# A change to a kernel

A Trainium2 kernel in raw Bass. Each change is traced through the code before it is run; then its result is given, and at the end why.

## The inputs

From the reference program:

~~~python
kernel_name = 'mk_decoder_postln_d1_seqx_r4_4f60dd'
~~~

The reference program's inputs, by name, type and shape:

~~~text
x: float32 [4, 512, 256]
ctx_1024: float32 [4, 512, 256]
L0_attn_q_w: float32 [256, 256]
L0_attn_k_w: float32 [256, 256]
L0_attn_v_w: float32 [256, 256]
L0_attn_b_w: float32 [4, 256]
L0_attn_convq_w: float32 [256, 4]
L0_attn_convk_w: float32 [256, 4]
L0_attn_convv_w: float32 [256, 4]
L0_attn_fir_s: float32 [4, 64, 3]
L0_attn_fir_l: float32 [4, 64, 31]
L0_attn_fir_wd: float32 [4, 64, 64]
L0_attn_g1_w: float32 [512, 316]
L0_attn_g1_b: float32 [512]
L0_attn_g2_w: float32 [20, 512]
L0_attn_g2_b: float32 [20]
L0_attn_value_bias: float32 [4]
L0_attn_log_temp: float32 [4]
L0_attn_floor_logit: float32 [4]
L0_attn_onorm_w: float32 [64]
L0_attn_o_w: float32 [256, 256]
L0_xattn_Wq: float32 [256, 256]
L0_xattn_bq: float32 [256]
L0_xattn_Wk: float32 [256, 256]
L0_xattn_bk: float32 [256]
L0_xattn_Wv: float32 [256, 256]
L0_xattn_bv: float32 [256]
L0_xattn_Wo: float32 [256, 256]
L0_xattn_bo: float32 [256]
L0_ffn_w_gate: int32 [768, 256]
L0_ffn_w_up: int32 [768, 256]
L0_ffn_w_down: int32 [256, 768]
~~~

## The kernel

This version passes the check below. Parts that the changes do not touch are left out, as marked.

~~~python
from contextlib import ExitStack
import numpy as np
import concourse.bass as bass
from concourse import mybir
F32 = mybir.dt.float32
I32 = mybir.dt.int32
BF16 = mybir.dt.bfloat16
ALU = mybir.AluOpType
ACT = mybir.ActivationFunctionType
AX = mybir.AxisListType
P = 128
B, L, D = 4, 512, 256
H, DK = 4, 64
KT = D // P
TT = L // P
# ... lines 16 to 19 left out
GH = 2 * D
NG = 5
HID = 768
MF = HID // P
XH, XD = 16, 16
TOPK = 6
PIECE = 8
NPIECE = D // PIECE
# ... lines 28 to 33 stand in the diff
    c["ident"] = np.eye(P)
    row, col = i[:, None] % DK, i[None, :] % DK
# ... lines 36 to 40 left out
    lev = np.zeros((P, LEVELS - 1, DK // 2))
    for k in range(1, LEVELS):
# ... lines 43 to 49 stand in the diff
    c["select"] = sel
    t = np.arange(HALF)
    f = np.arange(P)
    dft, inv = np.zeros((HALF, 4, P)), np.zeros((P, 4, HALF))
# ... lines 54 to 59 left out
    c["dft"] = dft.reshape(2, P, 4 * P).transpose(1, 0, 2).reshape(P, -1)
    c["idft"] = inv.reshape(P, -1)
    z = np.ones((P, 2, XH)); z[0, 0] = 0.0
    c["not_dc"] = z.reshape(P, -1)
    c["is_dc"] = (1.0 - z).reshape(P, -1)
# ... lines 65 to 71 stand in the diff
    def at(self, rnd, k):
        return rnd * self.n + (self.base + k)
    def two_before(self, rnd):
        return rnd * self.n + (self.base - self.n)
def carve(arena, sizes, at=0):
# ... lines 77 to 110 left out
def layer(nc, dr, out):
    ctx = ExitStack()
    with ctx:
        def sb(name, shape, dt=F32):
            return ctx.enter_context(nc.sbuf_tensor(name, shape, dt))
        def signals(stage, names, free, pair=False):
            return {n: Signal(nc.alloc_semaphore(name=f"{n}_{stage}"), k, (k * pair + 1) if n in free else 0)
# ... lines 118 to 120 left out
        banks = ctx.enter_context(nc.psum_tensor("bank", [P, 8, 512], F32))
        bank = [banks[:, i, :] for i in range(8)]
# ... lines 123 to 125 left out
        arena = sb("arena", [P, 30624])
        v_tiles = v_win[:, :, :].rearrange("p (t two) c -> p t two c", two=2)
        const_shapes = {n: a.shape[1] for n, a in shape_constants().items() if n not in LATE_CONST}
        const = {n: sb("c_" + n, [P, w]) for n, w in const_shapes.items()}
# ... lines 130 to 140 stand in the diff
        wg = as_bf16(late["wg"])
        wd = ffn[0].bitcast(BF16)[:, 0:MF * D].rearrange("p (k n) -> p k n", k=MF)
        stats = sb("stats", [P, BT, NG, 3, H])
        unused = sb("unused", [P, 2, DK])
        def stat_of(b, n, s):
# ... lines 146 to 159 stand in the diff
        xkv_b = sb("xkv_b", [1, 2 * D])
        xo_b = sb("xo_b", [P, D])
        g2_bias = sb("g2_bias", [P, NG * H])
        gate_par = sb("gate_par", [P, 3, H])
# ... lines 164 to 169 left out
        late_loaded = Signal(ctx.enter_context(nc.semaphore("late_loaded")), 0)
# ... lines 171 to 177 left out
        s1 = signals(1, {
# ... lines 179 to 184 left out
        with nc.Block() as block:
            @block.sync
            def _(sp):
                for n in free_1:
                    sp.sem_inc(s1[n].sem, s1[n].base)
                def load_xT(u, b):
                    sp.dma_start(A1[u]["xT"], dr["xT"][b].rearrange("(k p) t -> p k t", p=P))\
                        .then_inc(s1[f"xT_in{u}"].sem, 16)
                def load(dst, src):
                    sp.dma_start(dst, src).then_inc(loaded.sem, 16)
                    n_loads[0] += 1
                load_xT(0, 0)
                sp.dma_start(qkv_w[:], dr["qkv_wT"].rearrange("(k p) n -> p k n", p=P)).then_inc(first_loaded.sem, 16)
                sp.dma_start(conv_w[:], dr["conv_w"].rearrange("(m p) j -> p m j", p=P)).then_inc(first_loaded.sem, 16)
# ... lines 199 to 212 stand in the diff
                load(xq_b[:], dr["xq_b"].rearrange("(a n) -> a n", a=1))
                load(xkv_b[:], dr["xkv_b"].rearrange("(a n) -> a n", a=1))
                load(xo_b[:], dr["xo_b"].partition_broadcast(P))
                load(g2_bias[:], dr["g2_b"].partition_broadcast(P))
                load(gate_par[:, :, :].rearrange("p a h -> p (a h)"), dr["gate_par"].partition_broadcast(P))
                with sp.Fori(1, B // 2) as pair:
                    for u in range(2):
                        sp.wait_ge(s1["proj"].sem, s1["proj"].two_before(pair * 2 + u))
                        load_xT(u, pair * 2 + u)
            @block.tensor
            def _(pe):
                pair_bank = lambda u, m: bank[2 * u + m]
                def project(u, b):
                    pe.wait_ge(s1[f"xT_in{u}"].sem, s1[f"xT_in{u}"].at(pair, 16))
                    pe.wait_ge(s1["sh_out"].sem, s1["sh_out"].two_before(b))
                    for m in range(KT):
                        for k in range(KT):
                            i = nc.tensor.matmul(pair_bank(u, m)[:], qkv_w[:, k, (m + 4) * P:(m + 5) * P], A1[u]["xT"][:, k, :],
                                                 start=(k == 0), stop=(k == KT - 1))
                        i.then_inc(s1["proj"].sem, 1)
                def turn_v(u, b):
                    pe.wait_ge(s1["silu"].sem, s1["silu"].at(b, 2))
                    for w in range(4):
                        pe.wait_ge(s1["v_out"].sem, s1["v_out"].at(b - 1, w + 1))
# ... lines 237 to 241 left out
                        i.then_inc(s1["v_turned"].sem, 1)
                def turn_short(u, b):
                    pe.wait_ge(s1["sh_conv"].sem, s1["sh_conv"].at(b, 6))
                    for i2 in range(2):
                        for t in range(2):
                            for k in range(KT):
                                i = nc.tensor.transpose(pair_bank(u, i2)[:, t * D + k * P:t * D + (k + 1) * P],
# ... lines 249 to 255 stand in the diff
                    project(1, b1)
# ... lines 257 to 261 left out
            def _(act):
                a = nc.scalar.activation
                act.wait_ge(first_loaded.sem, 16 * 4)
                def taps_last(u, b):
                    for m in range(KT):
                        act.wait_ge(s1["proj"].sem, s1["proj"].at(b, m + 1))
                        a(A1[u]["acc"][:, m, :], bank[2 * u + m][:], ACT.Copy, scale=conv_w[:, m + 4, CONV_K - 1:CONV_K])\
                            .then_inc(s1["tap_last"].sem, 1)
                def silus(u, b):
                    for m in range(KT):
                        act.wait_ge(s1["conv"].sem, s1["conv"].at(b, 3 * m + 3))
# ... lines 273 to 278 left out
                def short_out(u, b):
                    for i2 in range(2):
                        act.wait_ge(s1["sh_turned"].sem, s1["sh_turned"].at(b, i2 + 1))
                        nc.scalar.copy(short[:, bass.ds(b * TT + 2 * i2, 2), :],
                                       bank[2 * u + i2][:].rearrange("p (t c) -> p t c", t=2)).then_inc(s1["sh_out"].sem, 1)
# ... lines 284 to 294 left out
                a(inv_temp[:], gate_par[:, 1, :], ACT.Exp, scale=-1.0).then_inc(ready.sem, 1)
                a(floor[:], gate_par[:, 2, :], ACT.Tanh, scale=0.5).then_inc(ready.sem, 1)
            @block.vector
            def _(dve):
# ... lines 299 to 305 stand in the diff
                            if j == 1:
                                dve.wait_ge(s1["tap_last"].sem, s1["tap_last"].at(b, m + 1))
                            else:
                                dve.wait_ge(s1["conv"].sem, s1["conv"].at(b, 3 * m + j - 1))
                            tap_one(nc, A1[u]["acc"][:, m, :], bank[2 * u + m], m + 4, j).then_inc(s1["conv"].sem, 1)
                def short_conv(u, b):
                    dve.wait_ge(s1["silu"].sem, s1["silu"].at(b, 2))
                    for k in range(KT):
                        for j in range(FIR_S):
                            src = A1[u]["vT"][:, k, DK - j:DK - j + L]
                            w = short_w[:, k, FIR_S - 1 - j:FIR_S - j]
                            if j == 0:
                                dve.wait_ge(s1["sh_out"].sem, s1["sh_out"].two_before(b))
                                v.tensor_scalar(A1[u]["sh"][:, k, :], src, w, None, ALU.mult).then_inc(s1["sh_conv"].sem, 1)
                                continue
                            dve.wait_ge(s1["sh_conv"].sem, s1["sh_conv"].at(b, FIR_S * k + j))
# ... lines 322 to 331 left out
                v.tensor_copy(inv_temp5[:], over_last(inv_temp[:], NG)).then_inc(ready.sem, 1)
                v.tensor_scalar(floor[:], floor[:], 0.5, 0.5, ALU.mult, ALU.add).then_inc(ready.sem, 1)
                dve.wait_ge(ready.sem, 4)
                v.tensor_scalar(keep[:], floor[:], -4.0, 1.0, ALU.mult, ALU.add).then_inc(ready.sem, 1)
                g2b = g2_bias[:].rearrange("p (h g) -> p h g", g=NG)
                v.tensor_tensor(g2b[:, :, NG - 1], g2b[:, :, NG - 1], gate_par[:, 0, :], ALU.add).then_inc(ready.sem, 1)
            @block.gpsimd
            def _(pool):
                g = nc.gpsimd
# ... lines 341 to 346 stand in the diff
        filtered = arena[:, 0:WL].rearrange("p (f t c) -> p f t c", f=2, c=D)
        SHORT, DELTA, PLAIN, WIDE, LONG = range(NG)
        TOEP = 2 * DK * PIECE
        toep = [arena[:, WL + i * TOEP:WL + (i + 1) * TOEP].rearrange("p (f c) -> p f c", c=PIECE) for i in range(TOEP_BUFS)]
        A2 = carve(arena, {
            "xT": (KT, L), "kq": (2, 4, L), "k_tok": (2, TT, D), "v_sc": (TT, D),
            "above": (TT, 2, KT, DK), "cross": (TT, 2, KT, DK), "atT": (TT, 2, KT, P), "X": (TT, 2, KT, DK),
            "XT": (TT, 2, P), "Z": (2, 2, 4, DK // 2), "full": (TT, 2, KT, P),
            "S": (2, KT, P), "ss": (32,), "ks": (16,), "C": (16,), "root": (TT, H), "rn": (2, 2 * TT, H), "th": (16,),
            "v_piece": (2, PIECE, B * NJ), "fir_s": (4, DK)},
# ... lines 357 to 359 left out
        A2["sq"] = A2["XT"].rearrange("p t e c -> p (t e c)").rearrange("p (k c) -> p k c", k=KT)
        k_sq = A2["above"].rearrange("p t e k c -> p (t e k c)")
        kq_of = lambda b: A2["kq"][:, b % 2, :, :]
        kT_of, qT_of = (lambda b: kq_of(b)[:, 0:KT, :]), (lambda b: kq_of(b)[:, KT:2 * KT, :])
# ... lines 364 to 370 stand in the diff
            "x_turned": 10, "xt_out": 12, "end_mm": 6, "full_out": 6, "ks_mm": 3, "r_out": 3,
            "u_mm": 4, "u_out": 4, "s_mm": 3, "s_out": 3, "o_mm": 4, "o_out": 4, "early_sq": 32, "corner": 0,
            "v_copied": 1, "fir_mm": 1, "windows_out": 1, "turn_mm": 1, "fir_out": 1}, ())
        toep_in = [ctx.enter_context(nc.semaphore(f"toep_in{i}")) for i in range(TOEP_BUFS)]
# ... lines 375 to 380 stand in the diff
        zw_pair = lambda th: banks[:, zw_first[th]:zw_first[th] + 2, 0:P]
        turn_bank = lambda th: bank[6 + th]
# ... lines 383 to 395 left out
        with nc.Block() as block:
# ... lines 397 to 399 left out
                    sp.dma_start(A2["xT"], dr["xT"][b].rearrange("(k p) t -> p k t", p=P)).then_inc(s2["xT_in"].sem, 16)
# ... lines 401 to 413 left out
                sp.wait_ge(s2["beta_mm"].sem, 1)
# ... lines 415 to 419 left out
                        sp.wait_ge(s2["beta_mm"].sem, s2["beta_mm"].at(b + 1, 1))
# ... lines 421 to 424 left out
            def _(pe):
                mm = nc.tensor.matmul
                def narrow(dst, stationary, moving):
                    for c in (0, DK):
                        i = mm(dst[c:c + DK, :], stationary[:, c:c + DK], moving, start=True, stop=True)
                    return i
                def project(b, m):
                    if m == 0:
                        pe.wait_ge(s2["xT_in"].sem, s2["xT_in"].at(b, 16))
                    if m >= 2:
                        pe.wait_ge(s2["conv"].sem, s2["conv"].at(b, 3 * (m - 1)))
                    elif b:
                        pe.wait_ge(s2["attn_out"].sem, s2["attn_out"].at(b - 1, 4))
                    for k in range(KT):
                        i = mm(proj_bank(m)[:], qkv_w[:, k, m * P:(m + 1) * P], A2["xT"][:, k, :],
                               start=(k == 0), stop=(k == KT - 1))
# ... lines 441 to 451 stand in the diff
                    if n:
                        pe.wait_ge(s2["windows_out"].sem, n)
                    behind = n if first else n - 1
                    if behind > 0:
                        pe.wait_ge(s2["fir_out"].sem, behind)
                    for c in range(PIECE):
                        i = mm(bank[FIR_BANK][32 * (c % 4):32 * (c % 4) + 32, (c // 4) * P:(c // 4 + 1) * P],
                               A2["v_piece"][:, n % 2, c, :], toep[n % TOEP_BUFS][:, :, c], start=True, stop=True)
                    i.then_inc(s2["fir_mm"].sem, 1)
                    if not first:
                        to_tokens(n - 1)
# ... lines 463 to 471 left out
                def turn_k(b):
                    pe.wait_ge(s2["silu"].sem, s2["silu"].at(b, 2))
                    if b:
                        pe.wait_ge(s2["xt_out"].sem, s2["xt_out"].at(b - 1, 12))
                    for i2 in range(2):
                        for t in range(2):
                            for k in range(KT):
                                i = nc.tensor.transpose(turn_bank(i2)[:, t * D + k * P:t * D + (k + 1) * P],
                                                        kT_of(b)[:, k, (2 * i2 + t) * P:(2 * i2 + t + 1) * P], ident[:])
                        i.then_inc(s2["k_turned"].sem, 1)
                def q_norms(b):
                    pe.wait_ge(s2["squares"].sem, s2["squares"].at(b, 2))
# ... lines 484 to 492 stand in the diff
                        pe.wait_ge(s2["full_out"].sem, s2["full_out"].at(b - 1, 6))
# ... lines 494 to 498 left out
                def gram(b, th):
                    pe.wait_ge(s2["kT_out"].sem, s2["kT_out"].at(b, th + 1))
                    if th == 0:
                        pe.wait_ge(s2["ss_eps"].sem, s2["ss_eps"].at(b, 1))
# ... lines 503 to 521 left out
                        pe.wait_ge(s2["silu"].sem, s2["silu"].at(b, 4))
# ... lines 523 to 526 left out
                            pe.wait_ge(s2["beta_th"].sem, s2["beta_th"].at(b, 1))
# ... lines 528 to 602 left out
                def inverse(b, more):
# ... lines 604 to 616 left out
                    blocks_back(b, 1)
                    if more:
# ... lines 619 to 624 stand in the diff
                        i = mm(bank[KS_BANK][:, p * P:(p + 1) * P], kT_of(b)[:, p, t * P:(t + 1) * P], A2["S"][:, t % 2, p, :],
                               start=True, stop=True)
                    i.then_inc(s2["ks_mm"].sem, 1)
                def updates(b, t, more):
# ... lines 629 to 631 left out
                    else:
                        pe.wait_ge(s2["v_scaled"].sem, s2["v_scaled"].at(b, 1))
                        pe.wait_ge(s2["full_out"].sem, s2["full_out"].at(b, 6))
                        if more:
                            pe.wait_ge(s2["beta_th"].sem, s2["beta_th"].at(b + 1, 1))
# ... lines 637 to 665 left out
                def recurrence(b, more):
# ... lines 667 to 672 left out
                    if more:
                        pe.wait_ge(s2["conv"].sem, s2["conv"].at(b + 1, 12))
                    filter_piece(piece[0], first=True)
# ... lines 676 to 681 stand in the diff
                    filter_piece(piece[3])
# ... lines 683 to 700 left out
                    outputs(b, 3)
# ... lines 702 to 712 stand in the diff
                to_tokens(OPENING - 1)
# ... lines 714 to 720 left out
            def _(act):
# ... lines 722 to 729 left out
                def tap_last(b, m):
                    act.wait_ge(s2["proj"].sem, s2["proj"].at(b, m + 1))
                    a(kq_of(b)[:, m, :], proj_bank(m)[:], ACT.Copy, scale=conv_w[:, m, CONV_K - 1:CONV_K])\
                        .then_inc(s2["tap_last"].sem, 1)
                def silu(b, m):
                    act.wait_ge(s2["conv"].sem, s2["conv"].at(b, 3 * m + 3))
                    a(kq_of(b)[:, m, :], kq_of(b)[:, m, :], ACT.Silu).then_inc(s2["silu"].sem, 1)
                def filter_out(n, first=False):
# ... lines 738 to 740 left out
                    nc.scalar.copy(A2["fir_s"], bank[FIR_BANK][:, 0:D].rearrange("p (g t) -> p g t", g=4)[:, :, ::-1])\
                        .then_inc(s2["windows_out"].sem, 1)
                def tokens_out(n):
                    act.wait_ge(s2["turn_mm"].sem, n + 1)
# ... lines 745 to 753 stand in the diff
                        nc.scalar.copy(tok_of(b)[:, 2 * i2:2 * i2 + 2, :],
                                       turn_bank(i2)[:].rearrange("p (t c) -> p t c", t=2)).then_inc(s2["k_out"].sem, 1)
                def q_squares(b):
                    for m in range(KT):
                        act.wait_ge(s2["silu"].sem, s2["silu"].at(b, m + 3))
                        a(A2["sq"][:, m, :], qT_of(b)[:, m, :], ACT.Square).then_inc(s2["squares"].sem, 1)
# ... lines 760 to 769 left out
                def xt_out(b, k, th):
                    n = 2 * (k - 1) + th
                    act.wait_ge(s2["x_turned"].sem, s2["x_turned"].at(b, n + 1))
                    nc.scalar.copy(A2["XT"][:, 2 * th:2 * th + 2, :, :],
                                   turn_bank(th)[:].rearrange("p (t e c) -> p t e c", t=2, e=2)).then_inc(s2["xt_out"].sem, 1)
                def inverse(b, more):
                    for k in range(1, LEVELS):
# ... lines 777 to 780 left out
                        if more and k >= 3:
                            silu(b + 1, k - 3)
                        head_squares(b, 3 * (k - 1), 3)
                    for th in range(2):
                        act.wait_ge(s2["end_mm"].sem, s2["end_mm"].at(b, 2 * th + 2))
# ... lines 786 to 791 stand in the diff
                    nc.scalar.copy(A2["U"], bank[KS_BANK][:, D:2 * D]).then_inc(s2["u_out"].sem, 1)
# ... lines 793 to 821 left out
                for m in range(4):
# ... lines 823 to 828 stand in the diff
                q_squares(0)
                filter_out(0, first=True)
                for n in range(1, OPENING):
# ... lines 832 to 840 left out
            def _(dve):
                v = nc.vector
                def conv(b, m):
                    for j in range(1, CONV_K):
                        if j == 1:
                            dve.wait_ge(s2["tap_last"].sem, s2["tap_last"].at(b, m + 1))
                        else:
                            dve.wait_ge(s2["conv"].sem, s2["conv"].at(b, 3 * m + j - 1))
                        tap_one(nc, kq_of(b)[:, m, :], proj_bank(m), m, j).then_inc(s2["conv"].sem, 1)
                def k_squares(b):
                    dve.wait_ge(s2["k_out"].sem, s2["k_out"].at(b, 2))
                    flat = tok_of(b).rearrange("p t c -> p (t c)")
                    v.tensor_tensor(k_sq, flat, flat, ALU.mult).then_inc(s2["c_steps"].sem, 1)
# ... lines 854 to 857 left out
                def k_factors(b):
                    if b:
                        dve.wait_ge(s2["norms"].sem, s2["norms"].at(b - 1, 2))
                    dve.wait_ge(s2["beta_th"].sem, s2["beta_th"].at(b, 1))
                    v.tensor_scalar(A2["ss"][:, 16:32], A2["th"], 0.5, 0.5, ALU.mult, ALU.add).then_inc(s2["beta_out"].sem, 1)
                    dve.wait_ge(s2["c_steps"].sem, s2["c_steps"].at(b, 2))
                    v.tensor_scalar(A2["ks"], A2["ks"], 1e-6, None, ALU.add).then_inc(s2["c_steps"].sem, 1)
                    dve.wait_ge(s2["c_steps"].sem, s2["c_steps"].at(b, 3))
                    v.reciprocal(A2["ks"], A2["ks"]).then_inc(s2["c_steps"].sem, 1)
# ... lines 867 to 875 stand in the diff
                    v.tensor_tensor(kk, kk, over_last(A2["root"][:, 2 * i2:2 * i2 + 2, :].rearrange("p t h -> p (t h)"), DK),
                                    ALU.mult).then_inc(s2["k_scaled"].sem, 1)
                def gram_masks(b, th):
# ... lines 879 to 885 left out
                    v.tensor_tensor(x, diagonal, wide(const["level0"][:]), ALU.mult).then_inc(s2["x_out"].sem, 1)
                    dve.wait_ge(s2["x_out"].sem, s2["x_out"].at(b, 2 * th + 1))
                    x = x.rearrange("p t e c -> p (t e) c")
                    v.tensor_tensor(x, x, over_tiles(const["ident2"][:], 4), ALU.add).then_inc(s2["x_out"].sem, 1)
# ... lines 890 to 936 left out
                    v.tensor_tensor(A2["R"], A2["v_sc"][:, t, :], bank[KS_BANK][:, 0:D], ALU.subtract).then_inc(s2["r_out"].sem, 1)
                def state_out(b, t):
                    dve.wait_ge(s2["s_mm"].sem, s2["s_mm"].at(b, t + 1))
                    v.tensor_tensor(A2["S"][:, (t + 1) % 2, :, :], bank[S_BANK][:, 0:D].rearrange("p (k c) -> p k c", k=KT),
                                    over_tiles(const["blocks"][:], KT), ALU.mult).then_inc(s2["s_out"].sem, 1)
# ... lines 942 to 949 left out
                def recurrence(b, more):
# ... lines 951 to 955 left out
                    output_out(b, 0)
# ... lines 957 to 965 stand in the diff
                    rest(b, 2)
# ... lines 967 to 978 left out
                for m in range(4):
                    conv(0, m)
# ... lines 981 to 986 stand in the diff
                gram_masks(0, 0)
# ... lines 988 to 1005 left out
                    pool.wait_ge(s2["ss_eps"].sem, s2["ss_eps"].at(b, 1))
# ... lines 1007 to 1041 left out
                        copy_piece(piece[-1] + 2)
        A3 = []
# ... lines 1044 to 1050 stand in the diff
            a3["onT"] = a3["hdnT"][:, 0:KT, :]
            a3["pd"] = a3["sq_a"][:, 0:TT * D].rearrange("p (t c) -> p t c", t=TT)
            a3["on"], a3["xr"] = a3["pv"], a3["ps"]
            A3.append(a3)
        SEEN = (DELTA, WIDE, LONG)
# ... lines 1056 to 1062 stand in the diff
        def of_batch(b):
            return stats[:, b * TT:(b + 1) * TT, :, :, :]
        def squares_of(u, i):
            x = (A3[u]["sq_b"], A3[u]["sq_a"][:, 0:TT * D], A3[u]["sq_a"][:, TT * D:])[i]
# ... lines 1067 to 1069 left out
        with nc.Block() as block:
            @block.sync
            def _(sp):
                for n in free_3:
                    sp.sem_inc(s3[n].sem, s3[n].base)
                sp.dma_start(g1x_w, dr["g1x_wT"].rearrange("(k p) n -> p k n", p=P)).then_inc(g1x_in.sem, 16)
# ... lines 1076 to 1078 left out
                        sp.wait_ge(s3["hdn_mm"].sem, s3["hdn_mm"].two_before(b))
# ... lines 1080 to 1093 left out
            def _(pe):
# ... lines 1095 to 1100 left out
                        pe.wait_ge(s3["st_out"].sem, s3["st_out"].at(b, 0))
# ... lines 1102 to 1104 left out
                    i.then_inc(s3["st_turned"].sem, 1)
                def hidden(u, b, m):
# ... lines 1107 to 1109 left out
                    if m >= 2:
                        pe.wait_ge(s3["gelu"].sem, s3["gelu"].at(b, m - 1))
                    elif u:
                        pe.wait_ge(s3["gelu"].sem, s3["gelu"].at(b - 1, m + 3))
# ... lines 1114 to 1116 left out
                    if m == 0:
                        pe.wait_ge(s3["st_out"].sem, s3["st_out"].at(b, 1))
                    mm(bank[2 + m % 2][:], g1s_w[0:60, m * P:(m + 1) * P], A3[u]["statT"][0:60, :],
                       start=False, stop=True).then_inc(s3["hdn_mm"].sem, 1)
                def logits(u, b):
                    pe.wait_ge(s3["gelu"].sem, s3["gelu"].at(b, GH // P))
                    if u == 0:
# ... lines 1124 to 1134 stand in the diff
                    pe.wait_ge(s3["p_sd"].sem, s3["p_sd"].at(b, 2))
                    if u:
                        pe.wait_ge(s3["st_out"].sem, s3["st_out"].at(b, 1))
# ... lines 1138 to 1152 left out
                            i = nc.tensor.transpose(bank[2 + k][:, t * P:(t + 1) * P], A3[u]["on"][:, t, k * P:(k + 1) * P],
                                                    ident[:])
# ... lines 1155 to 1164 left out
                for pair in range(B // 2):
                    b0, b1 = pair * 2, pair * 2 + 1
                    statistics(0, b0)
                    for m in range(GH // P):
# ... lines 1169 to 1180 stand in the diff
                    turn_o(1, b1)
                    project(1, b1)
            @block.scalar
            def _(act):
# ... lines 1185 to 1192 left out
                def statistics_out(u, b):
                    act.wait_ge(s3["st_turned"].sem, s3["st_turned"].at(b, 1))
                    nc.scalar.copy(A3[u]["statT"][0:60, :], bank[0][0:60, :]).then_inc(s3["st_out"].sem, 1)
                def gelu(u, b, m):
# ... lines 1197 to 1202 stand in the diff
                def mix_squares(u, b):
                    for i2 in range(2):
                        act.wait_ge(s3["mix_mm"].sem, s3["mix_mm"].at(b, i2 + 1))
                        a(A3[u]["sq_b"][:, i2 * 2 * D:(i2 + 1) * 2 * D], mix_bank(u, i2)[:], ACT.Square)\
                            .then_inc(s3["mix_sq"].sem, 1)
                def turned_out(u, b):
                    for k in range(KT):
                        act.wait_ge(s3["o_turned"].sem, s3["o_turned"].at(b, k + 1))
                        a(A3[u]["onT"][:, k, :], bank[2 + k][:], ACT.Copy, scale=onorm[:, 0:1]).then_inc(s3["oT_out"].sem, 1)
                def round_(pair, first, more):
                    b0, b1 = pair * 2, pair * 2 + 1
                    statistics_out(0, b0)
                    for m in range(GH // P):
# ... lines 1216 to 1221 stand in the diff
                    exp(0, b0)
                    for m in range(GH // P):
# ... lines 1224 to 1229 stand in the diff
                    turned_out(0, b0)
                    turned_out(1, b1)
# ... lines 1232 to 1244 left out
            def _(dve):
                v = nc.vector
                def reduce_branch(u, b, i):
                    n = SEEN[i]
                    v.tensor_reduce(stat_of(b, n, 0), branch(n, b), AX.X, ALU.add).then_inc(s3["red"].sem, 1)
# ... lines 1250 to 1252 left out
                    v.tensor_reduce(stat_of(b, n, 1), squares_of(u, i), AX.X, ALU.add).then_inc(s3["sq_used"].sem, 1)
# ... lines 1254 to 1259 left out
                flat = lambda x: x.rearrange("p t h g -> p t (h g)")
                groups = lambda x: x.rearrange("p t h g -> p (t h) g")
# ... lines 1262 to 1268 stand in the diff
                                    ALU.mult).then_inc(s3["lg_pre"].sem, 1)
                    dve.wait_ge(s3["lg_pre"].sem, s3["lg_pre"].at(b, 2))
                    v.tensor_reduce(mx, groups(lg), AX.X, ALU.max).then_inc(s3["lg_pre"].sem, 1)
                    dve.wait_ge(s3["lg_pre"].sem, s3["lg_pre"].at(b, 3))
                    v.tensor_tensor(groups(lg), groups(lg), over_last(mx, NG), ALU.subtract).then_inc(s3["lg_pre"].sem, 1)
                def softmax_after(u, b):
                    lg, w, mx = A3[u]["lg"], A3[u]["w"], A3[u]["mx"].rearrange("p t h -> p (t h)")
                    dve.wait_ge(s3["lg_exp"].sem, s3["lg_exp"].at(b, 1))
                    v.tensor_reduce(mx, groups(lg), AX.X, ALU.add).then_inc(s3["lg_post"].sem, 1)
                    dve.wait_ge(s3["lg_post"].sem, s3["lg_post"].at(b, 1))
                    v.reciprocal(mx, mx).then_inc(s3["lg_post"].sem, 1)
                    dve.wait_ge(s3["lg_post"].sem, s3["lg_post"].at(b, 2))
                    v.tensor_tensor(A3[u]["mx"], A3[u]["mx"], over_tiles(keep[:], TT), ALU.mult).then_inc(s3["lg_post"].sem, 1)
                    dve.wait_ge(s3["lg_post"].sem, s3["lg_post"].at(b, 3))
                    v.tensor_tensor(groups(w), groups(lg), over_last(mx, NG), ALU.mult).then_inc(s3["lg_post"].sem, 1)
                    dve.wait_ge(s3["lg_post"].sem, s3["lg_post"].at(b, 4))
                    w4 = w[:, :, :, 0:NG - 1]
                    v.tensor_tensor(w4, w4, over_tiles(over_last(floor[:], NG - 1), TT), ALU.add)\
                        .then_inc(s3["lg_post"].sem, 1)
                def weigh(u, b):
                    dve.wait_ge(s3["lg_post"].sem, s3["lg_post"].at(b, 5))
# ... lines 1290 to 1305 left out
                        v.tensor_tensor(A3[u]["on"][:, 2 * i2:2 * i2 + 2, :].rearrange("p t (h c) -> p (t h) c", h=H),
                                        mix_bank(u, i2)[:].rearrange("p (g c) -> p g c", c=DK),
                                        over_last(A3[u]["rh"][:, i2 * 8:i2 * 8 + 8], DK), ALU.mult).then_inc(s3["o_norm"].sem, 1)
# ... lines 1309 to 1317 left out
                        dve.wait_ge(s3["st_turned"].sem, s3["st_turned"].at(b - 2, 1))
# ... lines 1319 to 1342 left out
            def _(pool):
                g = nc.gpsimd
                give_back(s2.values())
                heads = lambda x: x.rearrange("p t (h c) -> p t h c", h=H)
# ... lines 1347 to 1349 left out
                        pool.wait_ge(s3["lg_post"].sem, s3["lg_post"].at(b, 5))
# ... lines 1351 to 1387 left out
        with nc.Block() as block:
# ... lines 1389 to 1399 left out
            def _(pe):
# ... lines 1401 to 1422 left out
                def project_q(u, b):
# ... lines 1424 to 1428 left out
                    for f in range(4):
                        o = qf_bank(u, f // 2)[:, (f % 2) * D:(f % 2 + 1) * D]
                        for k in range(KT):
# ... lines 1432 to 1438 stand in the diff
                    pe.wait_ge(s4["cf_out"].sem, s4["cf_out"].at(b, 2))
# ... lines 1440 to 1443 left out
                    for f in range(4):
                        o = kvf_bank(u, f)[:]
                        for k in range(KT):
# ... lines 1447 to 1453 stand in the diff
                    if u == 0:
# ... lines 1455 to 1485 left out
                def project_o(u, b):
# ... lines 1487 to 1489 left out
                    for t in range(TT):
                        for k in range(KT):
                            i = mm(y4_bank(u, t // 2)[:, (t % 2) * D:(t % 2 + 1) * D], A4[u]["oT"][:, k, t * P:(t + 1) * P],
                                   xo_w[:, k, :], start=(k == 0), stop=(k == KT - 1))
# ... lines 1494 to 1500 stand in the diff
                    project_q(0, b0)
# ... lines 1502 to 1899 left out
def kernel(**inputs):
# ... lines 1901 to 1933 left out
    dr = {n: nc.dram_tensor("in_" + n, v.shape, mybir.dt.from_np(v.dtype), kind="ExternalInput").ap()
# ... lines 1935 to 1939 left out
~~~

## The check

Each version is built for the chip and then run in the instruction-level simulator with its race detector on. The run must end, and the outputs must be finite and agree with the reference within bounds. A version can fail by a data race, a semaphore race, a deadlock, NaN or inf, wrong values, a read of memory that it has not written, or a refusal by the build. The simulator fills memory that was never written with NaN and refuses most reads of bytes that still belong to an earlier tile.

## Change 1, to the kernel above

~~~diff
--- before.py
+++ after.py
@@ -28,6 +28,8 @@
 TOEP_BUFS = 4
 HALF = L // 2
 BIG = 3.0e38
+COLS = 32
+PADS = 8
 def shape_constants():
     i = np.arange(P)
     c = {}
@@ -43,7 +45,10 @@
         even = i[:DK][(i[:DK] >> k) % 2 == 0]
         lev[:, k - 1, :] = ((row >> k) % 2 == 1) & ((row >> (k + 1)) == (even[None, :] >> (k + 1)))
     c["levels"] = lev.reshape(P, -1)
-    c["heads"] = (i[:, None] // DK == np.arange(2)[None, :])
+    heads = np.zeros((P, KT, COLS))
+    for m in range(KT):
+        heads[i, m, 2 * m + i // DK] = 1.0
+    c["heads"] = heads
     sel = np.zeros((4, B, NJ, 2, 4, B, NJ // 2))
     for par in range(2):
         sel[:, :, par::2, par] = np.eye(4 * B * (NJ // 2)).reshape(4, B, NJ // 2, 4, B, NJ // 2)
@@ -65,7 +70,7 @@
     row = np.zeros((P, P)); row[0, 0] = L
     c["dc_row"] = row
     return {n: np.ascontiguousarray(a.astype(np.float32).reshape(P, -1)) for n, a in c.items()}
-LATE_CONST = ("dft", "idft")
+LATE_CONST = ("dft", "idft", "not_dc", "is_dc", "dc_row")
 class Signal:
     def __init__(self, sem, per_round, base=0):
         self.sem, self.n, self.base = sem, per_round, base
@@ -130,11 +135,10 @@
         ident = const["ident"]
         levels = const["levels"][:, :].rearrange("p (k c) -> p k c", k=LEVELS - 1)
         late = carve(v_win[:, :, :].rearrange("p t c -> p (t c)"), {
-            "dft": (2, 4 * P), "idft": (4, HALF), "xq_w": (KT, D), "xkv_w": (KT, 2 * D), "xo_w": (KT, D),
+            "dft": (2, 4 * P), "idft": (4, HALF), "not_dc": (2, XH), "is_dc": (2, XH), "dc_row": (1, P), "xq_w": (KT, D), "xkv_w": (KT, 2 * D), "xo_w": (KT, D),
             "ffn_int": (2, KT * HID), "wg": (KT * HID // 2,)})
         dft, idft, xq_w, xkv_w, xo_w = (late[n] for n in ("dft", "idft", "xq_w", "xkv_w", "xo_w"))
-        not_dc = const["not_dc"][:, :].rearrange("p (a h) -> p a h", a=2)
-        is_dc = const["is_dc"][:, :].rearrange("p (a h) -> p a h", a=2)
+        not_dc, is_dc, dc_row = (late[n] for n in ("not_dc", "is_dc", "dc_row"))
         qkv_w = sb("qkv_w", [P, KT, 3 * D])
         ffn = [late["ffn_int"][:, 0, :], late["ffn_int"][:, 1, :], qkv_w[:, :, :].rearrange("p k n -> p (k n)")]
         as_bf16 = lambda w: w.bitcast(BF16)[:, 0:KT * HID].rearrange("p (k n) -> p k n", k=KT)
@@ -146,14 +150,14 @@
             return stats[:, bass.ds(b * TT, TT), n, s, :]
         ffn_in = Signal(ctx.enter_context(nc.semaphore("ffn_in")), 0)
         ffn_ready = Signal(ctx.enter_context(nc.semaphore("ffn_ready")), 0)
-        beta_w = sb("beta_w", [P, KT, H])
+        beta_w = sb("beta_w", [P, KT, COLS])
         conv_w = sb("conv_w", [P, 6, CONV_K])
         short_w = sb("short_w", [P, KT, FIR_S])
         g1x_w = carve(arena, {"g1x_w": (KT, GH)}, at=29600)["g1x_w"]
         wu = as_bf16(g1x_w.rearrange("p k n -> p (k n)"))
         g1s_w = sb("g1s_w", [P, GH])
         g1_bias = sb("g1_bias", [P, GH // P])
-        g2_w = sb("g2_w", [P, GH // P, NG * H])
+        g2_w = sb("g2_w", [P, GH // P, COLS])
         onorm = sb("onorm", [P, 1])
         ow_w = sb("ow_w", [P, KT, D])
         xq_b = sb("xq_b", [1, D])
@@ -199,14 +203,14 @@
                 sp.dma_start(short_w[:], dr["fir_s"].rearrange("(k p) j -> p k j", p=P)).then_inc(first_loaded.sem, 16)
                 sp.dma_start(ident[:], dr["c_ident"]).then_inc(first_loaded.sem, 16)
                 load_xT(1, 1)
-                load(beta_w[:], dr["b_wT"].rearrange("(k p) n -> p k n", p=P))
                 for n in const:
                     if n != "ident":
                         load(const[n][:], dr["c_" + n])
-                sp.wait_ge(s1["pads"].sem, 7)
+                sp.wait_ge(s1["pads"].sem, PADS)
                 load(g1s_w[0:60, :], dr["g1s_wT"])
                 load(g1_bias[:], dr["g1_b"])
-                load(g2_w[:], dr["g2_wT"].rearrange("(k p) n -> p k n", p=P))
+                load(beta_w[:, :, 0:H], dr["b_wT"].rearrange("(k p) n -> p k n", p=P))
+                load(g2_w[:, :, 0:NG * H], dr["g2_wT"].rearrange("(k p) n -> p k n", p=P))
                 load(onorm[0:DK, :], dr["onorm"].rearrange("(p a) -> p a", a=1))
                 load(onorm[DK:P, :], dr["onorm"].rearrange("(p a) -> p a", a=1))
                 load(ow_w[:], dr["o_wT"].rearrange("(k p) n -> p k n", p=P))
@@ -249,7 +253,7 @@
                                                         A1[u]["sh"][:, k, (2 * i2 + t) * P:(2 * i2 + t + 1) * P], ident[:])
                         i.then_inc(s1["sh_turned"].sem, 1)
                 pe.wait_ge(first_loaded.sem, 16 * 4)
-                pe.wait_ge(s1["pads"].sem, 7)
+                pe.wait_ge(s1["pads"].sem, PADS)
                 with pe.Fori(0, B // 2) as pair:
                     b0, b1 = pair * 2, pair * 2 + 1
                     project(0, b0)
@@ -299,7 +303,7 @@
                 v = nc.vector
                 v.memset(g1s_w[32:64, :], 0.0).then_inc(s1["pads"].sem, 1)
                 dve.wait_ge(first_loaded.sem, 16 * 4)
-                dve.wait_ge(s1["pads"].sem, 7)
+                dve.wait_ge(s1["pads"].sem, PADS)
                 def conv(u, b):
                     for m in range(KT):
                         for j in range(1, CONV_K):
@@ -341,6 +345,8 @@
                 for u in range(2):
                     g.memset(A1[u]["vT"][:, 0, 0:DK], 0.0).then_inc(s1["pads"].sem, 1)
                     g.memset(A1[u]["vT"][:, 1, 0:DK], 0.0).then_inc(s1["pads"].sem, 1)
+                g.memset(beta_w[:], 0.0).then_inc(s1["pads"].sem, 1)
+                g.memset(g2_w[:], 0.0).then_inc(s1["pads"].sem, 1)
                 g.memset(half_exp[:, 0, :], -0.5).then_inc(s1["pads"].sem, 1)
                 g.memset(half_exp[:, 1, :], 0.5).then_inc(s1["pads"].sem, 1)
         WL = B * NJ * D
@@ -364,7 +370,7 @@
         tok_of = lambda b: A2["k_tok"][:, b % 2, :, :]
         norms_of = lambda b, a: A2["rn"][:, b % 2, a * TT:(a + 1) * TT, :]
         s2 = signals(2, {
-            "xT_in": 16, "proj": 4, "tap_last": 4, "conv": 12, "silu": 4, "squares": 2, "beta_mm": 1, "ssq_mm": 1,
+            "xT_in": 16, "proj": 4, "tap_last": 4, "conv": 12, "silu": 4, "squares": 2, "beta_mm": 1, "beta_rows": 1, "beta_rows_out": 1, "ssq_mm": 1, "q_rows": 1, "q_rows_out": 1,
             "k_turned": 2, "k_out": 2, "beta_th": 1, "beta_out": 1, "ss_eps": 1, "norms": 2, "c_steps": 5,
             "k_scaled": 2, "k_back": 2, "kT_out": 2, "gram": 2, "cross_out": 2,
             "attn_mm": 2, "attn_out": 4, "v_scaled": 1, "z_mm": 10, "z_out": 10, "w_mm": 10, "x_out": 24,
@@ -375,6 +381,8 @@
         OPENING = 4
         PER_ROUND = (NPIECE - OPENING) // B
         pieces_of = lambda b: range(OPENING + b * PER_ROUND, OPENING + (b + 1) * PER_ROUND)
+        heads = const["heads"][:, :].rearrange("p (m c) -> p m c", m=KT)
+        by_token = lambda x: x.rearrange("p (t c) -> p t c", t=TT)
         KS_BANK, FIR_BANK, S_BANK, O_BANK = 2, 3, 4, 5
         zw_first = (4, 0)
         zw_bank = lambda th, i: bank[zw_first[th] + i]
@@ -441,11 +449,14 @@
                     i.then_inc(s2["proj"].sem, 1)
                 def beta(b):
                     pe.wait_ge(s2["conv"].sem, s2["conv"].at(b, 9))
-                    for t in range(TT):
-                        for k in range(KT):
-                            i = mm(bank[KS_BANK][:, t * H:(t + 1) * H], A2["xT"][:, k, t * P:(t + 1) * P], beta_w[:, k, :],
+                    for k in range(KT):
+                        for t in range(TT):
+                            i = mm(bank[KS_BANK][COLS * t:COLS * (t + 1), 0:P], beta_w[:, k, :], A2["xT"][:, k, t * P:(t + 1) * P],
                                    start=(k == 0), stop=(k == KT - 1))
-                    i.then_inc(s2["beta_mm"].sem, 1)
+                    i.then_inc(s2["beta_rows"].sem, 1)
+                def turn_beta(b):
+                    pe.wait_ge(s2["beta_rows_out"].sem, s2["beta_rows_out"].at(b, 1))
+                    nc.tensor.transpose(bank[KS_BANK][:, P:2 * P], A2["R"][:, 0:P], ident[:]).then_inc(s2["beta_mm"].sem, 1)
                 def filter_piece(n, first=False):
                     pe.wait_ge(toep_in[n % TOEP_BUFS], 32 * (n // TOEP_BUFS + 1))
                     pe.wait_ge(s2["v_copied"].sem, n + 1)
@@ -484,9 +495,12 @@
                     pe.wait_ge(s2["k_out"].sem, s2["k_out"].at(b, 1))
                     for m in range(KT):
                         for t in range(TT):
-                            c = t * H + 2 * m
-                            i = narrow(turn_bank(0)[:, c:c + 2], A2["sq"][:, m, t * P:(t + 1) * P], const["heads"][:])
-                    i.then_inc(s2["ssq_mm"].sem, 1)
+                            i = mm(turn_bank(0)[COLS * t:COLS * (t + 1), 0:P], heads[:, m, :], A2["sq"][:, m, t * P:(t + 1) * P],
+                                   start=(m == 0), stop=(m == KT - 1))
+                    i.then_inc(s2["q_rows"].sem, 1)
+                def turn_norms(b):
+                    pe.wait_ge(s2["q_rows_out"].sem, s2["q_rows_out"].at(b, 1))
+                    nc.tensor.transpose(turn_bank(0)[:, P:2 * P], A2["R"][:, P:2 * P], ident[:]).then_inc(s2["ssq_mm"].sem, 1)
                 def turn_back(b, i2):
                     pe.wait_ge(s2["k_scaled"].sem, s2["k_scaled"].at(b, i2 + 1))
                     if b:
@@ -619,6 +633,8 @@
                         beta(b + 1)
                     corner(b, 0)
                     corner(b, 1)
+                    if more:
+                        turn_beta(b + 1)
                 def state_part(b, t):
                     pe.wait_ge(s2["s_out"].sem, s2["s_out"].at(b, t))
                     for p in range(KT):
@@ -676,6 +692,8 @@
                     if more:
                         q_norms(b + 1)
                     filter_piece(piece[1])
+                    if more:
+                        turn_norms(b + 1)
                     state_part(b, 1)
                     filter_piece(piece[2])
                     updates(b, 1, more)
@@ -702,11 +720,14 @@
                 for m in range(4):
                     project(0, m)
                 beta(0)
+                turn_beta(0)
                 turn_k(0)
                 pe.wait_ge(s2["conv"].sem, s2["conv"].at(0, 12))
                 filter_piece(0, first=True)
                 q_norms(0)
-                for n in range(1, OPENING):
+                filter_piece(1)
+                turn_norms(0)
+                for n in range(2, OPENING):
                     filter_piece(n)
                 turn_back(0, 0)
                 turn_back(0, 1)
@@ -745,9 +766,12 @@
                     nc.scalar.copy(filtered[:, :, :, n * PIECE:(n + 1) * PIECE].rearrange("p f t c -> p f c t"),
                                    bank[FIR_BANK][:, D:2 * D].rearrange("p (f c t) -> p f c t", f=2, c=PIECE))\
                         .then_inc(s2["fir_out"].sem, 1)
+                def beta_rows_out(b):
+                    act.wait_ge(s2["beta_rows"].sem, s2["beta_rows"].at(b, 1))
+                    nc.scalar.copy(A2["R"][:, 0:P], bank[KS_BANK][:, 0:P]).then_inc(s2["beta_rows_out"].sem, 1)
                 def beta_tanh(b):
                     act.wait_ge(s2["beta_mm"].sem, s2["beta_mm"].at(b, 1))
-                    a(A2["th"], bank[KS_BANK][:, 0:16], ACT.Tanh, scale=0.5).then_inc(s2["beta_th"].sem, 1)
+                    a(A2["th"].rearrange("p (t h) -> p t h", t=TT), by_token(bank[KS_BANK][:, P:2 * P])[:, :, 0:H], ACT.Tanh, scale=0.5).then_inc(s2["beta_th"].sem, 1)
                 def k_tokens(b):
                     for i2 in range(2):
                         act.wait_ge(s2["k_turned"].sem, s2["k_turned"].at(b, i2 + 1))
@@ -786,6 +810,7 @@
                         nc.scalar.copy(A2["cross"][DK:P, 2 * th:2 * th + 2, :, :, :].rearrange("p t e k c -> p (t e k c)"),
                                        turn_bank(th)[DK:P, :]).then_inc(s2["xt_out"].sem, 1)
                     if more:
+                        beta_rows_out(b + 1)
                         beta_tanh(b + 1)
                 def u_out(b, t):
                     act.wait_ge(s2["u_mm"].sem, s2["u_mm"].at(b, t + 1))
@@ -823,6 +848,7 @@
                     tap_last(0, m)
                     if m:
                         silu(0, m - 1)
+                beta_rows_out(0)
                 beta_tanh(0)
                 k_tokens(0)
                 silu(0, 3)
@@ -867,9 +893,13 @@
                     dve.wait_ge(s2["c_steps"].sem, s2["c_steps"].at(b, 4))
                     dve.wait_ge(s2["beta_out"].sem, s2["beta_out"].at(b, 1))
                     v.tensor_tensor(A2["C"], A2["ks"], A2["ss"][:, 16:32], ALU.mult).then_inc(s2["c_steps"].sem, 1)
+                def q_rows_out(b):
+                    dve.wait_ge(s2["q_rows"].sem, s2["q_rows"].at(b, 1))
+                    v.tensor_copy(A2["R"][:, P:2 * P], turn_bank(0)[:, 0:P]).then_inc(s2["q_rows_out"].sem, 1)
                 def q_sums(b):
                     dve.wait_ge(s2["ssq_mm"].sem, s2["ssq_mm"].at(b, 1))
-                    v.tensor_scalar(A2["ss"][:, 0:16], turn_bank(0)[:, 0:16], 1e-6, None, ALU.add).then_inc(s2["ss_eps"].sem, 1)
+                    v.tensor_scalar(A2["ss"][:, 0:16].rearrange("p (t h) -> p t h", t=TT), by_token(turn_bank(0)[:, P:2 * P])[:, :, 0:H], 1e-6, None,
+                                    ALU.add).then_inc(s2["ss_eps"].sem, 1)
                 def k_scale(b, i2):
                     dve.wait_ge(s2["norms"].sem, s2["norms"].at(b, 1))
                     kk = tok_of(b)[:, 2 * i2:2 * i2 + 2, :].rearrange("p t (h c) -> p (t h) c", h=H)
@@ -957,9 +987,9 @@
                     if more:
                         k_sums(b + 1)
                         k_factors(b + 1)
+                        q_rows_out(b + 1)
+                        q_sums(b + 1)
                     rest(b, 1)
-                    if more:
-                        q_sums(b + 1)
                     state_out(b, 1)
                     statistic(b, 2)
                     output_out(b, 1)
@@ -981,6 +1011,7 @@
                 k_squares(0)
                 k_sums(0)
                 k_factors(0)
+                q_rows_out(0)
                 q_sums(0)
                 k_scale(0, 0)
                 k_scale(0, 1)
@@ -1044,7 +1075,7 @@
         for u in range(2):
             a3 = carve(arena, {
                 "xT": (KT, L), "x": (TT, D), "statT": (L,),
-                "hdnT": (GH // P, L), "lg": (TT, H, NG), "mx": (TT, H), "w": (TT, H, NG),
+                "hdnT": (GH // P, L), "lgr": (P,), "lg": (TT, H, NG), "mx": (TT, H), "w": (TT, H, NG),
                 "sq_b": (1024,), "sq_a": (2048,), "pv": (TT, D), "ps": (TT, D), "ssh": (TT * H,),
                 "rh": (TT * H,), "ln": (TT, 6), "mv": (TT, 2), "ve": (TT,), "rs": (TT,)}, at=B * NJ * D + u * 10600)
             a3["pwl"] = a3["hdnT"].rearrange("p k c -> p (k c)").rearrange("p (f t c) -> p f t c", t=TT, f=2)
@@ -1056,7 +1087,7 @@
         free_3 = ("hdn_mm", "oT_out", "o_norm", "sq_used", "res")
         s3 = signals(3, {
             "xT3_in0": 16, "xT3_in1": 16, "x3_in0": 16, "x3_in1": 16, "sq_out": 3, "red": 6, "sq_used": 3, "small": 2, "roots": 1,
-            "st_turned": 1, "st_out": 1, "hdn_mm": 4, "gelu": 4, "lg_mm": 1, "lg_pre": 4, "lg_exp": 1, "lg_post": 5,
+            "st_turned": 1, "st_out": 1, "hdn_mm": 4, "gelu": 4, "lg_mm": 1, "lg_rows": 1, "lg_rows_out": 1, "lg_pre": 4, "lg_exp": 1, "lg_post": 5,
             "p_wl": 2, "p_v": 1, "p_sd": 2, "mix_mm": 2, "mix_sq": 2, "mix_ss": 3,
             "r_head": 1, "o_turned": 2, "o_norm": 2, "oT_out": 2, "y_mm": 2, "res": 2, "ln_st": 9, "ln_rs": 1,
             "x1_out": 4}, free_3, pair=True)
@@ -1124,11 +1155,14 @@
                         pe.wait_ge(s3["res"].sem, s3["res"].at(b, 0))
                     else:
                         pe.wait_ge(s3["lg_pre"].sem, s3["lg_pre"].at(b - 1, 1))
-                    for t in range(TT):
-                        for k in range(GH // P):
-                            i = mm(bank[4][:, t * NG * H:(t + 1) * NG * H], A3[u]["hdnT"][:, k, t * P:(t + 1) * P],
-                                   g2_w[:, k, :], start=(k == 0), stop=(k == GH // P - 1))
-                    i.then_inc(s3["lg_mm"].sem, 1)
+                    for k in range(GH // P):
+                        for t in range(TT):
+                            i = mm(bank[4][COLS * t:COLS * (t + 1), 0:P], g2_w[:, k, :], A3[u]["hdnT"][:, k, t * P:(t + 1) * P],
+                                   start=(k == 0), stop=(k == GH // P - 1))
+                    i.then_inc(s3["lg_rows"].sem, 1)
+                def turn_logits(u, b):
+                    pe.wait_ge(s3["lg_rows_out"].sem, s3["lg_rows_out"].at(b, 1))
+                    nc.tensor.transpose(bank[4][:, P:2 * P], A3[u]["lgr"], ident[:]).then_inc(s3["lg_mm"].sem, 1)
                 def mix(u, b):
                     pe.wait_ge(s3["p_wl"].sem, s3["p_wl"].at(b, 2))
                     pe.wait_ge(s3["p_v"].sem, s3["p_v"].at(b, 1))
@@ -1169,12 +1203,14 @@
                         hidden(0, b0, m)
                     logits(0, b0)
                     statistics(1, b1)
+                    turn_logits(0, b0)
                     hidden(1, b1, 0)
                     hidden(1, b1, 1)
                     hidden(1, b1, 2)
                     hidden(1, b1, 3)
                     logits(1, b1)
                     mix(0, b0)
+                    turn_logits(1, b1)
                     mix(1, b1)
                     turn_o(0, b0)
                     project(0, b0)
@@ -1197,6 +1233,9 @@
                     act.wait_ge(s3["hdn_mm"].sem, s3["hdn_mm"].at(b, m + 1))
                     a(A3[u]["hdnT"][:, m, :], bank[2 + m % 2][:], ACT.Gelu, bias=g1_bias[:, m:m + 1])\
                         .then_inc(s3["gelu"].sem, 1)
+                def logits_out(u, b):
+                    act.wait_ge(s3["lg_rows"].sem, s3["lg_rows"].at(b, 1))
+                    nc.scalar.copy(A3[u]["lgr"], bank[4][:, 0:P]).then_inc(s3["lg_rows_out"].sem, 1)
                 def exp(u, b):
                     act.wait_ge(s3["lg_pre"].sem, s3["lg_pre"].at(b, 4))
                     a(A3[u]["lg"], A3[u]["lg"], ACT.Exp).then_inc(s3["lg_exp"].sem, 1)
@@ -1216,6 +1255,7 @@
                         if more and m < len(SEEN):
                             square(0, b0 + 2, m)
                         gelu(0, b0, m)
+                    logits_out(0, b0)
                     if first:
                         roots(1, b1)
                     statistics_out(1, b1)
@@ -1224,6 +1264,7 @@
                         gelu(1, b1, m)
                         if more and m < len(SEEN):
                             square(1, b1 + 2, m)
+                    logits_out(1, b1)
                     exp(1, b1)
                     mix_squares(0, b0)
                     mix_squares(1, b1)
@@ -1262,7 +1303,7 @@
                 def softmax_before(u, b):
                     lg, mx = A3[u]["lg"], A3[u]["mx"].rearrange("p t h -> p (t h)")
                     dve.wait_ge(s3["lg_mm"].sem, s3["lg_mm"].at(b, 1))
-                    v.tensor_tensor(flat(lg), bank[4][:, 0:80].rearrange("p (t n) -> p t n", t=TT),
+                    v.tensor_tensor(flat(lg), by_token(bank[4][:, P:2 * P])[:, :, 0:NG * H],
                                     over_tiles(g2_bias[:], TT), ALU.add).then_inc(s3["lg_pre"].sem, 1)
                     dve.wait_ge(s3["lg_pre"].sem, s3["lg_pre"].at(b, 1))
                     v.tensor_tensor(flat(lg), flat(lg), over_tiles(inv_temp5[:, :, :].rearrange("p h g -> p (h g)"), TT),
@@ -1432,7 +1473,7 @@
                             i = mm(o, A4[u]["XFT"][:, k, f * P:(f + 1) * P], xq_w[:, k, :], start=(k == 0),
                                    stop=(k == KT - 1 and f > 0))
                         if f == 0:
-                            i = mm(o, const["dc_row"][0:1, :], xq_b[:], start=False, stop=True)
+                            i = mm(o, dc_row[0:1, 0, :], xq_b[:], start=False, stop=True)
                         if f % 2:
                             i.then_inc(s4["qf_mm"].sem, 1)
                 def project_kv(u, b):
@@ -1447,7 +1488,7 @@
                             i = mm(o, A4[u]["CFT"][:, k, f * P:(f + 1) * P], xkv_w[:, k, :], start=(k == 0),
                                    stop=(k == KT - 1 and f > 0))
                         if f == 0:
-                            i = mm(o, const["dc_row"][0:1, :], xkv_b[:], start=False, stop=True)
+                            i = mm(o, dc_row[0:1, 0, :], xkv_b[:], start=False, stop=True)
                         i.then_inc(s4["kvf_mm"].sem, 1)
                 def correlation(u, b):
                     pe.wait_ge(s4["cc"].sem, s4["cc"].at(b, 6))
@@ -1494,7 +1535,7 @@
                         if t % 2:
                             i.then_inc(s4["y4_mm"].sem, 1)
                 pe.wait_ge(s4["sentinels"].sem, 4)
-                pe.wait_ge(late_loaded.sem, 16 * 5)
+                pe.wait_ge(late_loaded.sem, 16 * 8)
                 def round_(pair, more):
                     b0, b1 = pair * 2, pair * 2 + 1
                     forward_x(0, b0)
~~~

### Trace

1. The diff, hunk by hunk.
   - `COLS = 32` and `PADS = 8` are added.
   - `heads` becomes [P, KT, 32].
   - Three more constants join `LATE_CONST`, and the `late` carve grows.
   - `beta_w` and `g2_w` are padded to 32 columns.
   - SP: the `beta_w` load moves after the pads wait. `beta_w` and `g2_w` load only their real columns.
   - SP, PE and DVE waits on `pads` go from 7 to `PADS`.
   - Pool: two memsets are added, each with `.then_inc(s1["pads"].sem, 1)`.
   - `s2`: four signals are added, plus `heads` and `by_token`.
   - `beta`/`turn_beta`: rows in bank 2, through `R[:, 0:P]`, turned into columns P:2P.
   - `q_norms`/`turn_norms`: the same in bank 6, through `R[:, P:2P]`.
   - ACT `beta_rows_out` and DVE `q_rows_out` are added. `q_sums` moves before `rest(b, 1)`.
   - Stage 3: `lgr`, `lg_rows`, `lg_rows_out` and `turn_logits` in bank 4.
   - Stage 4: `dc_row` is read from `late`. The `late_loaded` count goes from 5 to 8.

2. `heads`. For i = 70, m = 1 the column is 2 + 1 = 3. For i = 5, m = 0 it is 0. The return flattens this to 64 columns, and `p (m c)` reads it back. Head order 2m + i//DK matches the old `t * H + 2 * m`. Values agree.

3. Does interleaving four accumulation groups in one bank break sums? In `beta`, k = 0 runs t = 0..3 with start, into partitions 0, 32, 64 and 96, and k = 1 then adds. The Trainium skill's PSUM page says a first matmul clears bits over the bank times only the quadrants written, and that groups in different quadrants are independent. Each t owns one quadrant with M = 32. Sums survive, in bank 6 and bank 4 too.

4. Are all 128 rows defined before each transpose? Four quadrants of 32 rows are written, the padded columns of `beta_w` and `g2_w` being zeroed by memset and those of `heads` by the constant. Output column 32t + h is read by `by_token(...)[:, :, 0:H]`, so th index t*4 + h is kept. Layout closes.

5. `R` is shared with `rest`. `beta_rows_out(b+1)` writes it after `beta_rows`, which PE raises after its earlier `updates(b-1, ...)` reads; matmuls complete in program order. `turn_beta(b+1)` reads it in `inverse(b)`, before the recurrence's `ks_mm` that lets DVE write `R`. For `q_rows_out(b+1)`, `q_sums(b+1)` waits `ssq_mm`, raised by the transpose that read `R`, and only then does `rest(b, 1)` write `R`. Ordered. The carving of `R` (lines 357 to 359) is left out, so any alias remains unseen.

6. Can `turn_norms` hang? PE waits `q_rows_out(b+1)` after `filter_piece(piece[1])`. DVE reaches it after `output_out(b, 0)`, `k_sums` and `k_factors`. The first transpose of `k` precedes `q_norms`, which waits `k_out`, and `rest(b, 1)` already stood behind those DVE steps. Nothing printed in those DVE steps asks for `state_part(b, 1)`. No cycle in the printed lines. In the opening, `filter_piece(1)` needs `windows_out` 1 from `filter_out(0)`, which ACT issues after `q_squares(0)`. It runs.

7. Stage 3: `lgr` adds 128 floats. The carve sums to 10104 of the 10600 stride. `logits(1, b1)` waits `lg_pre(b1 - 1, 1)`, after the DVE read of bank 4. `turn_logits(1, b1)` follows `mix(0, b0)`; the DVE order of `softmax_before(1, ...)` against `weigh(0, ...)` is left out, so that pairing stays undecided.

8. Late constants: five names and three weights make eight loads, matching `16 * 8`; the load lines are left out. PE waits for them before the `dc_row` read. DVE or Pool readers of `not_dc` are not printed.

9. The pads count. Old increments: DVE `v.memset(g1s_w[32:64, :], 0.0)` gives 1. The Pool loop gives 2 trips of 2, that is 4. The two `half_exp` memsets give 2. The total is 7, which is the old wait exactly. The new ones are `g.memset(beta_w[:], 0.0)` and `g.memset(g2_w[:], 0.0)`, so the total is 9. The hunk prints the whole Pool sequence from the loop to `WL`, so no memset is removed there.

10. Does `PADS = 8` still name one set of increments? It does not. Pool raises 8 on its own: 4 vT, `beta_w`, `g2_w`, and two `half_exp`. DVE raises 1. A wait for 8 passes with DVE's 1 and Pool's first 7, or with Pool's 8 and none from DVE. Nothing orders DVE's memset against Pool's. The architecture page of the Trainium skill says that engines run independently and synchronize only through semaphores.

11. Consequences. Where Pool's 8 meet the wait, SP issues `load(g1s_w[0:60, :], dr["g1s_wT"])` while DVE may still zero partitions 32 to 63: overlapping writes on partitions 32 to 59. Where DVE arrives early, the missing increment is Pool's `half_exp[:, 1, :]`, whose bytes none of the three printed stage 1 waiters plainly uses next. In that order `beta_w` and `g2_w` are already zeroed, since they come 5th and 6th on Pool.

12. Which is met first? The ambiguous wait is present on every schedule, on SP, PE and DVE; the DVE queue itself issues its memset first, so its own wait is ambiguous only in completion. The `g1s_w` overlap needs Pool to finish eight memsets before DVE's first, or a detector that follows the weakest set. The semaphore fault ranks first, the data race second. The forecast is a semaphore race on `pads`: a threshold of 8 over 9 increments from two unordered engines.

Verdict before the run: it fails with a semaphore race (chance of passing: 6 in 100).

### Result

The version failed with a semaphore race.

~~~text
SemaphoreRace: SP (I-70) waits for semaphore $118 pads_1 >= 8, which can be met by Pool (I-530) (incremented it to 1), Pool (I-531) (incremented it to 2), DVE (I-425) (incremented it to 3), Pool (I-532) (incremented it to 4), Pool (I-533) (incremented it to 5), Pool (I-534) (incremented it to 6), Pool (I-535) (incremented it to 7), Pool (I-536) (incremented it to 8) and also by Pool (I-530) (incremented it to 1), Pool (I-531) (incremented it to 2), Pool (I-532) (incremented it to 4), Pool (I-533) (incremented it to 5), Pool (I-534) (incremented it to 6), Pool (I-535) (incremented it to 7), Pool (I-536) (incremented it to 8), Pool (I-537) (incremented it to 9): on hardware the wait may pass after either.
~~~

## Trying a fix

Steps 9 and 10 found this fault: SP (I-70) waits for `pads_1` >= 8 over nine increments, DVE (I-425) and Pool (I-530) to (I-537). The line at fault is `PADS = 8`; setting it to 9 mends the SP, PE and DVE waits together.

~~~diff
--- before.py
+++ after.py
@@ -30,5 +30,5 @@
 BIG = 3.0e38
 COLS = 32
-PADS = 8
+PADS = 9
 def shape_constants():
     i = np.arange(P)
~~~

A wait for 9 needs all eight Pool memsets and the one of DVE, so only one set of increments can meet it, and the `g1s_w` load follows the memset. None of the nine increments stands behind a `pads` wait, so no hang should arise. The remaining risk is a fault this one hid: an alias of `R`, or the stage 3 order of `turn_logits(1, b1)` after `mix(0, b0)`, both resting on left-out lines. Chance of passing: 88 in 100.

The patched version passed the check.

The pass confirms that 9 names one set of increments and that the doubts about `R` and the stage 3 order do not fail in the simulator; the patched version was not run on a chip. The patch cures the fault: each `pads` wait again stands behind both engines' memsets. It adds no order beyond the original rule of waiting for all, and gives up no part of the change.

## Why change 1 failed

Where every increment is 1, as here, an increment that a wait does not count is safe only when it is ordered after the wait or after the increments that the wait counted; here nothing orders the increment of DVE against those of Pool, so, with these nine increments as they stand, the threshold has to count all nine. Before the change, the total was 1 + 4 + 2 = 7, equal to the wait, so every increment was required.

On a chip, SP could load `g1s_w[0:60, :]` while DVE still zeroed partitions 32 to 59 and erased weights. The Trainium skill's architecture page states that engines run in parallel and synchronize only through semaphores. DVE's memset would have to lag Pool's eight.

The trace in hindsight. Steps 9 and 10 decided the case, and they hold: the recount of the increments, and the two sets that can meet the wait. Step 11's overlap on partitions 32 to 59 is a second consequence by the printed lines, though the message names only the semaphore; the patched version closes it too, since the load now waits for the DVE memset. Steps 5, 6, 7 and 8 leaned on left-out lines (the carving of `R`, DVE steps of the recurrence, the order of `softmax_before`, the readers of `not_dc`). The pass covers those doubts in the simulator, because the patch touches none of that code.

To carry over. When a change adds increments to a semaphore shared by two engines and replaces the wait's number, recount every increment per engine: where every increment is 1, a threshold below the total lets a wait pass with one engine's write still outstanding, unless each increment left uncounted is ordered after the wait or after the increments it counted.
